# A change to a kernel

A Trainium2 kernel in raw Bass. Each change is traced through the code before it is run; then its result is given, and at the end why.

## The inputs

From the reference program:

~~~python
kernel_name = 'mk_adaln_d1_jaxref_r8_50c447'
~~~

The reference program's inputs, by name, type and shape:

~~~text
L0_attn_x: float32 [8, 256, 128]
L0_attn_W_dq: float32 [32, 128]
L0_attn_W_uq: float32 [128, 32]
L0_attn_W_dkv: float32 [32, 128]
L0_attn_W_uk: float32 [128, 32]
L0_attn_W_uv: float32 [128, 32]
L0_attn_W_o: float32 [128, 128]
L0_ffn_router_w: float32 [128, 8]
L0_ffn_expert_bias: float32 [8]
L0_ffn_w1: float32 [8, 128, 128]
L0_ffn_w2: float32 [8, 128, 128]
L0_ffn_w3: float32 [8, 128, 128]
L0_ffn_sw1: float32 [128, 128]
L0_ffn_sw2: float32 [128, 128]
L0_ffn_sw3: float32 [128, 128]
L0_c: float32 [8, 128]
L0_wmod: float32 [128, 768]
~~~

## The kernel

This version passes the check below. Parts that the changes do not touch are left out, as marked.

~~~python
import concourse.bass as bass
import concourse.mybir as mybir
from contextlib import ExitStack
F32 = mybir.dt.float32
BF16 = mybir.dt.bfloat16
ALU = mybir.AluOpType
ACT = mybir.ActivationFunctionType
AX = mybir.AxisListType
B, T, C = 8, 256, 128
NH, HS = 16, 8
E, X = 8, 9
TI = T // 128
PARTS = 3
ROWS = PARTS * PARTS * HS
MROWS = ROWS + PARTS
SPAN = NH * T
RING = 4
UNITS = 12
GROUPS = NH // 4
# ... lines 20 to 31 stand in the diff
def wait(eng, sem, value):
    if not (isinstance(value, int) and value <= 0):
        eng.wait_ge(sem, value)
def alone(eng):
    eng.nop(nofuse=True)
def cols(b, width, start=0, n=None):
    return bass.ds(b * width + start, width if n is None else n)
# ... lines 39 to 52 stand in the diff
    with ctx:
        def sb(name, shape, dt=F32):
            return ctx.enter_context(nc.sbuf_tensor(name, shape, dt))
        def sem(name):
            return ctx.enter_context(nc.semaphore(name))
        qk_dram = nc.dram_tensor("qk_parts", (B, 2, PARTS, HS * NH, T), BF16, kind="Internal").ap()
        ident = sb("ident", [128, 128])
# ... lines 60 to 71 left out
        wm = sb("wm", [C, 6 * C])
        mod = sb("mod", [C, 4, B])
        gate_att = sb("gate_att", [128, B * C])
        gate_ffn = sb("gate_ffn", [128, B * C])
        router = sb("router", [C, E]); bias = sb("bias", [128, E])
        w_up = sb("w_up", [C, X, 2, C]); w_down = sb("w_down", [C, X, C])
        x_sb = sb("x_sb", [128, B * TI * C]); x2_sb = sb("x2_sb", [128, B * TI * C])
        v_sb = sb("v_sb", [128, B * TI * C])
# ... lines 80 to 85 left out
        xn = [sb(f"xn{n}", [128, TI, C]) for n in (1, 2)]
# ... lines 87 to 93 left out
        probs = sb("probs", [128, 6, 512])
        v_ones = sb("v_ones", [128, TI, NH, 32])
        yT = sb("yT", [128, 2, T])
        y_rec = sb("y_rec", [128, TI, 4]); y = sb("y", [128, TI, NH, HS])
        y_gated = sb("y_gated", [128, TI, C])
        r_max = sb("r_max", [128, TI]); r_in = sb("r_in", [128, TI, E]); r_exp = sb("r_exp", [128, TI, E])
        r_sum = sb("r_sum", [128, TI]); r_rec = sb("r_rec", [128, TI]); score = sb("score", [128, TI, E])
        biased = sb("biased", [128, TI, E]); above = sb("above", [128, TI, E, E])
        ahead = sb("ahead", [128, TI, E, E])
# ... lines 103 to 109 stand in the diff
        names = """ld_small ld_c ld_x ld_up ld_down ld_ones k_ident k_mask k_rest k_fill
            t_setup e_setup t_gate e_gate m_tanh m_sig m_silu m_wide gs_step ga_done
            ln1_stats ln1_mv ln1_ve ln1_rstd ln1_norm xT_ready hT_ready qk_ready part1 rest1 part2 part3
            v_ready v_saved qk_stored stacked s1_ready s1_max m_part1 m_rest1 m_part2 m_rest2 m_part3
            mT_ready mT_saved m_stacked
# ... lines 115 to 121 stand in the diff
        @block.sync
        def _(sp):
            for dst, src in ((wuq, W_uq), (wo, W_o), (wdq, W_dq), (wuk, W_uk), (wuv, W_uv), (wdkv, W_dkv)):
                sp.dma_start(dst[:], src).then_inc(S["ld_small"], DMA)
            sp.dma_start(w_up[:, 0:E, 0, :], w1.rearrange("e d h -> d e h")).then_inc(S["ld_up"], DMA)
            sp.dma_start(w_up[:, 0:E, 1, :], w3.rearrange("e d h -> d e h")).then_inc(S["ld_up"], DMA)
            sp.dma_start(w_up[:, E, 0, :], sw1).then_inc(S["ld_up"], DMA)
            sp.dma_start(w_up[:, E, 1, :], sw3).then_inc(S["ld_up"], DMA)
            sp.dma_start(w_down[:, 0:E, :], w2.rearrange("e h d -> h e d")).then_inc(S["ld_down"], DMA)
            sp.dma_start(w_down[:, E, :], sw2).then_inc(S["ld_down"], DMA)
# ... lines 132 to 140 stand in the diff
                    sp.wait_ge(S["qk_stored"], b * DMA + DMA)
                    wait(sp, S["s2_ready"], (b - RING + 1) * UNITS)
                    for i in range(PARTS):
                        src = qk_dram[bass.ds(b, 1), 0, i].rearrange("b (d h) t -> (b d) (h t)", d=HS)
                        sp.dma_start(q_stack[24 * i:24 * i + 24, ring(b)],
                                     src.unsqueeze(0).to_broadcast([PARTS, HS, SPAN])).then_inc(S["stacked"], DMA)
# ... lines 147 to 154 stand in the diff
            over_slots(sp, slot)
            sp.wait_ge(S["stored"], B * DMA)
        @block.gpsimd
        def _(pool):
            g = nc.gpsimd
            g.memset(ident[:], 0.0).then_inc(S["k_ident"], 1)
# ... lines 161 to 178 left out
            def inv_std(n, b):
                pool.wait_ge(S[f"ln{n}_mv"], at(b, 1))
                alone(pool)
                g.tensor_scalar(var_eps[n - 1][:], mean_var[n - 1][:, :, 1], EPS, None, ALU.add)\
                 .then_inc(S[f"ln{n}_ve"], 1)
                pool.wait_ge(S[f"ln{n}_ve"], at(b, 1))
                wait(pool, S[f"ln{n}_norm"], b)
                g.tensor_tensor(rstd[n - 1][:], var_eps[n - 1][:], neg_half[:], ALU.pow)\
                 .then_inc(S[f"ln{n}_rstd"], 1)
            def mask(b, u):
                pool.wait_ge(S["s2_exp"], at(b, UNITS, u))
                alone(pool)
                buf = probs[:, u % 6, :]
                v = buf.rearrange("k (h q) -> k h q", h=4) if u % 3 == 2 else \
                    buf.rearrange("k (h q) -> k h q", h=2)[:, :, 0:128]
# ... lines 194 to 227 stand in the diff
                        alone(pool)
                        g.tensor_scalar(mx_parts[:, 0], m, -1.0, None, ALU.mult).then_inc(S["m_part1"], 1)
# ... lines 230 to 237 left out
                         .then_inc(S["m_rest2"], 1)
                        pool.wait_ge(S["m_rest2"], at(b, 1))
# ... lines 240 to 247 stand in the diff
        def _(act):
            a = nc.scalar
            act.dma_start(c_sb[:], c).then_inc(S["ld_c"], DMA)
            act.dma_start(wm[:], wmod).then_inc(S["ld_c"], DMA)
            for n in range(4):
                k = B * TI // 4
                act.dma_start(x_sb[:, n * k * C:(n + 1) * k * C].rearrange("p (i c) -> p i c", c=C),
                              x.rearrange("b (i p) c -> p (b i) c", p=128)[:, n * k:(n + 1) * k, :])\
                   .then_inc(S["ld_x"], DMA)
            act.dma_start(router[:], router_w).then_inc(S["ld_c"], DMA)
            act.dma_start(bias[:], expert_bias.unsqueeze(0).to_broadcast([128, E])).then_inc(S["ld_c"], DMA)
            act.wait_ge(S["e_setup"], 1)
            a.activation(c_tanh[:], cT[:], ACT.Tanh, scale=0.5).then_inc(S["m_tanh"], 1)
            def exps(b, u):
# ... lines 262 to 320 stand in the diff
                         .then_inc(S["mT_saved"], 1)
                        act.wait_ge(S["mT_saved"], at(b, 1))
                        act.dma_start(q_stack[ROWS:MROWS, ring(b)], mx_rows[:, :]).then_inc(S["m_stacked"], DMA)
# ... lines 324 to 326 left out
        def _(dve):
# ... lines 328 to 340 left out
            v.tensor_scalar(c_sig[:], c_tanh[:], 1.0, 0.5, ALU.add, ALU.mult).then_inc(S["m_sig"], 1)
            dve.wait_ge(S["m_sig"], 1)
            v.tensor_tensor(c_silu[:], c_sig[:], cT[:], ALU.mult).then_inc(S["m_silu"], 1)
# ... lines 344 to 346 left out
            v.tensor_copy(w_vT[:], bank[3][:, 128:256]).then_inc(S["e_setup"], 1)
            dve.wait_ge(S["m_silu"], 1)
            v.tensor_copy(c_wide[:], c_silu[:].unsqueeze(2).to_broadcast([C, B, C])).then_inc(S["m_wide"], 1)
            dve.wait_ge(S["t_setup"], 5)
# ... lines 351 to 358 stand in the diff
                    dve.wait_ge(S["t_gate"], n + 1)
                    wait(dve, S["ga_done"], n)
                    v.tensor_scalar(g_sign, bank[(3, 4, 5, 7)[n]][:], 0.0, 2.0 * f, ALU.is_ge, ALU.mult)
                    v.tensor_scalar(g_neg, bank[(3, 4, 5, 7)[n]][:], -1.0, None, ALU.mult)\
                     .then_inc(S["gs_step"], 1)
                    dve.wait_ge(S["gs_step"], 2 * n + 1)
                    v.scalar_tensor_tensor(g_abs, g_neg, 0.25, bank[(3, 4, 5, 7)[n]][:], ALU.max, ALU.max)\
                     .then_inc(S["gs_step"], 1)
                    dve.wait_ge(S["gs_step"], 2 * n + 2)
                    v.scalar_tensor_tensor(dst, g_sign, -f, g_abs, ALU.add, ALU.mult)\
                     .then_inc(S["ga_done"], 1)
            def ln_stats(n, b, src):
                wait(dve, S[f"ln{n}_norm"], b)
                alone(dve)
                for i in range(TI):
                    last = v.bn_stats(stats[n - 1][:, i], src[:, cols(b, TI * C, i * C, C)])
                last.then_inc(S[f"ln{n}_stats"], 1)
                dve.wait_ge(S[f"ln{n}_stats"], at(b, 1))
                alone(dve)
                for i in range(TI):
                    last = v.bn_aggr(mean_var[n - 1][:, i], stats[n - 1][:, i])
                last.then_inc(S[f"ln{n}_mv"], 1)
            def ln_norm(n, b, src, used):
                dve.wait_ge(S[f"ln{n}_rstd"], at(b, 1))
                wait(dve, S[used], b)
                for i in range(TI):
                    last = v.tensor_scalar(xn[n - 1][:, i], src[:, cols(b, TI * C, i * C, C)],
                                           mean_var[n - 1][:, i, 0:1], rstd[n - 1][:, i:i + 1],
                                           ALU.subtract, ALU.mult)
                last.then_inc(S[f"ln{n}_norm"], 1)
            def row_max(b, u):
                dve.wait_ge(S["s1_ready"], at(b, UNITS, u))
                if u == 0:
                    wait(dve, S["m_part3"], b)
                if u < 4:
                    dst, n = mx[:, 4 * u:4 * u + 4, 0], 4
                else:
                    dst, n = mx[:, 2 * (u - 4):2 * (u - 4) + 2, 1], 2
# ... lines 397 to 418 stand in the diff
                step("r_scored", b, v.tensor_tensor(score[:], r_exp[:],
                                                    r_rec[:].unsqueeze(2).to_broadcast([128, TI, E]), ALU.mult))
                step("r_biased", b, v.tensor_tensor(biased[:], score[:],
# ... lines 422 to 426 left out
                step("r_tied", b, v.tensor_tensor(equal[:], equal[:],
                                                  earlier[:].unsqueeze(1).to_broadcast([128, TI, E, E]), ALU.mult))
                step("r_counted", b, v.tensor_tensor(above[:], above[:], equal[:], ALU.add))
                step("r_ranked", b, v.tensor_reduce(rank[:], above[:], AX.X, ALU.add))
# ... lines 431 to 497 stand in the diff
                                        gate_ffn[:, cols(b, C)].unsqueeze(1).to_broadcast([128, TI, C]),
                                        ALU.mult).then_inc(S["f_gated"], 1)
                        dve.wait_ge(S["f_gated"], at(b, 1))
# ... lines 501 to 508 stand in the diff
            mm, tr = nc.tensor.matmul, nc.tensor.transpose
            pe.wait_ge(S["k_ident"], 4)
            pe.wait_ge(S["ld_small"], 6 * DMA)
            pe.wait_ge(S["ld_c"], 4 * DMA)
            tr(bank[0][:, 0:B], c_sb[:], ident[0:B, 0:B])
            tr(bank[0][0:32, 128:256], wuq[:], ident[:])
            tr(bank[0][:, 256:384], wo[:], ident[:]).then_inc(S["t_setup"], 1)
# ... lines 516 to 518 left out
            mm(bank[1][0:32, 256:384], wuv[:], woT[:], start=True, stop=True).then_inc(S["t_setup"], 1)
            pe.wait_ge(S["e_setup"], 2)
            mm(bank[2][0:32, 0:128], wuk[:], w_q[:], start=True, stop=True).then_inc(S["t_setup"], 1)
            pe.wait_ge(S["e_setup"], 3)
            mm(bank[3][:, 0:128], wdkv[:], k_effT[:], start=True, stop=True)
            mm(bank[3][:, 128:256], wdkv[:], v_eff[:], start=True, stop=True).then_inc(S["t_setup"], 1)
            pe.wait_ge(S["m_silu"], 1)
            for n, s in enumerate((0, 1, 3, 4)):
# ... lines 527 to 540 stand in the diff
                    pe.wait_ge(S["stacked"], b * 4 * DMA + 4 * DMA)
                if u < 4:
                    mm(P_MAX[:], ident_bf[:], causal[:].rearrange("p h k -> p (h k)"), start=True, stop=False,
                       skip_group_check=True)
                    for j in range(4):
                        h = 4 * u + j
                        last = mm(P_MAX[:, j * 128:j * 128 + 128], q_stack[0:ROWS, ring(b, h * T, 128)],
                                  k_stack[0:ROWS, ring(b, h * T, 128)], start=False, stop=(j == 3),
                                  skip_group_check=True)
                else:
                    mm(P_MAX[:].rearrange("p (h k) -> p h k", h=2)[:, :, 128:256], ident_bf[:], causal[:, 0:2, :],
                       start=True, stop=False, skip_group_check=True)
                    for j in range(2):
                        h = 2 * (u - 4) + j
                        last = mm(P_MAX[:, j * T:j * T + T], q_stack[0:ROWS, ring(b, h * T + 128, 128)],
                                  k_stack[0:ROWS, ring(b, h * T, T)], start=False, stop=(j == 1),
                                  skip_group_check=True)
                last.then_inc(S["s1_ready"], 1)
            def exp_unit(b, u):
# ... lines 560 to 565 stand in the diff
                        h = 4 * g + 2 * r + j
                        last = mm(P_EXP[u % 2][:, j * T:j * T + T], k_stack[:, ring(b, h * T, 128)],
                                  q_stack[:, ring(b, h * T, T)], start=True, stop=True)
                else:
                    for j in range(4):
                        h = 4 * g + j
                        last = mm(P_EXP[u % 2][:, j * 128:j * 128 + 128],
                                  k_stack[:, ring(b, h * T + 128, 128)],
                                  q_stack[:, ring(b, h * T + 128, 128)], start=True, stop=True)
                last.then_inc(S["s2_ready"], 1)
            def probs_v(b, g):
# ... lines 577 to 587 stand in the diff
                       unit[:, j * 128:j * 128 + 128], start=True, stop=False, skip_group_check=True)
                for j in range(4):
                    unit = probs[:, (3 * g + j // 2) % 6, :]
                    last = mm(P_BACK[32 * j:32 * j + 32, 0:T], v_ones[:, 0, 4 * g + j, :],
                              unit[:, (j % 2) * T:(j % 2) * T + T], start=False, stop=True,
# ... lines 593 to 702 stand in the diff
        'L0_ffn_router_w', 'L0_ffn_expert_bias', 'L0_ffn_w1', 'L0_ffn_w2', 'L0_ffn_w3', 'L0_ffn_sw1', 'L0_ffn_sw2',
        'L0_ffn_sw3', 'L0_c', 'L0_wmod']
def kernel(**inputs):
# ... lines 706 to 710 left out
    for name in _INS:
        a = np.ascontiguousarray(inputs[name])
        arrays[f"in_{name}"] = a
        args.append(nc.dram_tensor(f"in_{name}", a.shape, mybir.dt.from_np(a.dtype), kind="ExternalInput").ap())
# ... lines 715 to 717 left out
~~~

## The check

Each version is built for the chip and then run in the instruction-level simulator with its race detector on. The run must end, and the outputs must be finite and agree with the reference within bounds. A version can fail by a data race, a semaphore race, a deadlock, NaN or inf, wrong values, a read of memory that it has not written, or a refusal by the build. The simulator fills memory that was never written with NaN and refuses most reads of bytes that still belong to an earlier tile. The race detector takes semaphore waits and drains, with what follows from them, as order. Queue order serves between TensorE's matmuls and transposes, except in the row-tile case below; on another engine it does not order a compute instruction's write after an earlier compute instruction's read, whatever the distance. It also counts as data races, when nothing orders them, two engines on one PSUM bank and 32-partition quadrant, reads included; two matmuls from different row tiles of one tiling mode into one bank and quadrant; and two Pool instructions in which different Q7 cores both read or both write the same 16 partitions, the cores being counted from each operand's start partition. A wait on an engine's compute instruction covers its earlier compute instructions. Most reads of SBUF or PSUM bytes last written under another tensor's name are refused, padding included.

## Change 1, to the kernel above

~~~diff
--- before.py
+++ after.py
@@ -20,12 +20,20 @@
 SCALE = float(HS) ** -0.5
 EPS = 1e-5
 MASKED = -1.0e38
-STEPS = 15
-HEADS_IN = (2, 3, 5, 6)
-HEADS_OUT = (3, 4, 6, 7)
-UP = 3
-FIRST, LAST = -3, B
-STEADY = range(2, B - 3)
+STEPS = 12
+LN1, X_T, QK, V = 0, 2, 3, 4
+MAX = 8
+M_SPLIT, M_T = 20, 22
+EXP = 24
+PV, Y_T = EXP + 4, EXP + 5
+RES = Y_T + 10
+LN2, H_T, ROUTE = RES + 1, RES + 2, RES + 3
+GW = ROUTE + 2
+UP = GW + 1
+HID, DOWN = UP + 1, UP + 2
+OUT = DOWN + X
+SLOTS = B + OUT // STEPS
+STEADY = range(OUT // STEPS + 1, B)
 DMA = 16
 def at(b, per, k=0):
     return b * per + k + 1
@@ -39,14 +47,33 @@
 def ring(b, start=0, n=SPAN):
     return bass.ds((b % RING) * SPAN + start, n)
 def over_slots(eng, slot):
-    def stages(t):
-        return [0 <= t + d < B for d in (3, 2, 1, 0, -1)]
-    for t in range(FIRST, STEADY.start):
-        slot(t, *stages(t))
+    for t in range(0, STEADY.start):
+        slot(t)
     with eng.Fori(STEADY.start, STEADY.stop) as t:
-        slot(t, True, True, True, True, True)
-    for t in range(STEADY.stop, LAST + 1):
-        slot(t, *stages(t))
+        slot(t)
+    for t in range(STEADY.stop, SLOTS):
+        slot(t)
+def due(t, s, first, count=1, every=1):
+    for k in range(count):
+        slots, step = divmod(first + k * every, STEPS)
+        b = t - slots
+        if step == s and (not isinstance(b, int) or 0 <= b < B):
+            yield b, k
+def wait_turn(pe, turns, me, b):
+    order = list(turns)
+    step = turns[me][0]
+    found = []
+    for name, (at_step, sem, per, k) in turns.items():
+        before = step - at_step - (order.index(name) >= order.index(me))
+        back = before // STEPS
+        if isinstance(b, int):
+            back = min(back, B - 1 - b)
+            if b + back < 0:
+                continue
+        found.append((back * STEPS + at_step, order.index(name), back, sem, per, k))
+    if found:
+        _, _, back, sem, per, k = max(found)
+        pe.wait_ge(sem, at(b + back, per, k))
 def build(nc, x, W_dq, W_uq, W_dkv, W_uk, W_uv, W_o, router_w, expert_bias,
           w1, w2, w3, sw1, sw2, sw3, c, wmod, out):
     ctx = ExitStack()
@@ -103,7 +130,7 @@
         equal = sb("equal", [128, TI, E, E]); rank = sb("rank", [128, TI, E]); gates = sb("gates", [128, TI, E])
         gates_wide = sb("gates_wide", [128, E, T])
         g_sign, g_neg, g_abs = probs[:, 0, :], probs[:, 1, :], probs[:, 2, :]
-        g_tanh = sb("g_tanh", [128, 2, T]); act_g = sb("act_g", [128, 2, T]); hidden = sb("hidden", [128, 2, T])
+        g_tanh = sb("g_tanh", [128, 2, T]); h_gated = sb("h_gated", [C, 2, T]); act_g = sb("act_g", [128, 2, T]); hidden = sb("hidden", [128, 2, T])
         f_out = sb("f_out", [128, TI, C]); o_sb = sb("o_sb", [128, TI, C])
         bank = [ctx.enter_context(nc.psum_tensor(f"bank{i}", [128, 512], F32)) for i in range(8)]
         P_MAX, P_EXP, P_UP, P_ACC, P_FRONT, P_BACK = bank[0], bank[1:3], bank[3:5], bank[5], bank[6], bank[7]
@@ -115,7 +142,7 @@
             v_placed s2_ready s2_exp s2_masked pv_ready yT_saved ytr_ready y_recip y_norm y_gate x2_ready
             ln2_stats ln2_mv ln2_ve ln2_rstd ln2_norm h2x_ready h2T_ready r_ready r_maxed r_shifted r_exped
             r_summed r_inv r_score r_biased r_ahead r_above r_equal r_tied r_counted r_ranked r_scored gates_ready
-            gw_ready gw_saved up_ready tanhed silued gated hid_ready down_ready f_gated o_ready stored"""
+            gw_ready gw_saved up_ready tanhed silued hg_ready hid_ready down_ready f_gated o_ready stored"""
         S = {n: sem(n) for n in names.split()}
         block = ctx.enter_context(nc.Block())
         N_SETUP = 4
@@ -132,9 +159,8 @@
             sp.wait_ge(S["k_fill"], 1)
             for b in range(RING):
                 sp.dma_start(k_stack[ROWS:MROWS, b * SPAN:(b + 1) * SPAN], ones_rows[:, :]).then_inc(S["ld_ones"], DMA)
-            def slot(t, LN, A, Bs, Cs, D):
-                if A:
-                    b = t + 2
+            def slot(t):
+                for b, _ in due(t, V, V):
                     sp.wait_ge(S["part3"], at(b, 1))
                     sp.dma_start(qk_dram[bass.ds(b, 1)].rearrange("b s i r t -> r (b s i) t"),
                                  qk_parts[:].rearrange("r s i t -> r (s i) t")).then_inc(S["qk_stored"], DMA)
@@ -147,8 +173,7 @@
                     src = qk_dram[bass.ds(b, 1), 1].rearrange("b i (d h) t -> (b i d) (h t)", d=HS)
                     sp.dma_start(k_stack[0:ROWS, ring(b)],
                                  src.unsqueeze(0).to_broadcast([PARTS, PARTS * HS, SPAN])).then_inc(S["stacked"], DMA)
-                if D:
-                    b = t - 1
+                for b, _ in due(t, OUT % STEPS, OUT):
                     sp.wait_ge(S["o_ready"], at(b, 1))
                     sp.dma_start(out[bass.ds(b, 1)].rearrange("b (i p) c -> p (b i) c", p=128), o_sb[:, :, :])\
                       .then_inc(S["stored"], DMA)
@@ -194,34 +219,29 @@
                 g.affine_select(out=v, in_=v, compare_op=ALU.is_ge, fill=0.0, base=0,
                                 pattern=[[0, 4 if u % 3 == 2 else 2], [1, 128]], channel_multiplier=-1)\
                  .then_inc(S["s2_masked"], 1)
-            def slot(t, LN, A, Bs, Cs, D):
-                if Cs:
-                    pool.wait_ge(S["v_saved"], at(t, 1))
-                    wait(pool, S["pv_ready"], t * GROUPS)
-                    alone(pool)
-                    g.tensor_copy(v_ones[:, :, :, 0:HS],
-                                  v_sb[:, cols(t, TI * C)].rearrange("p (i h d) -> p i h d", i=TI, h=NH))\
-                     .then_inc(S["v_placed"], 1)
+            def slot(t):
                 for s in range(STEPS):
-                    if Cs and s < 6:
-                        mask(t, 2 * s)
-                    if D and 1 <= s - UP < X:
-                        b, n = t - 1, s - UP
-                        pool.wait_ge(S["silued"], at(b, X, n))
-                        pool.wait_ge(S["gw_saved"], at(b, 4, (n - 1) // 2))
-                        g.tensor_tensor(act_g[:, n % 2, :], act_g[:, n % 2, :], gates_wide[:, n - 1, :], ALU.mult)\
-                         .then_inc(S["gated"], 1)
-                    if Cs and s < 6:
-                        mask(t, 2 * s + 1)
-                    if LN and s == 10:
-                        inv_std(1, t + 3)
-                    if A and s == 3:
-                        b = t + 2
+                    for b, _ in due(t, s, EXP):
+                        pool.wait_ge(S["v_saved"], at(b, 1))
+                        wait(pool, S["pv_ready"], b * GROUPS)
+                        alone(pool)
+                        g.tensor_copy(v_ones[:, :, :, 0:HS],
+                                      v_sb[:, cols(b, TI * C)].rearrange("p (i h d) -> p i h d", i=TI, h=NH))\
+                         .then_inc(S["v_placed"], 1)
+                    for b, u in due(t, s, EXP, UNITS):
+                        mask(b, u)
+                    for b, k in due(t, s, UP, E):
+                        pool.wait_ge(S["gw_saved"], at(b, 4, k // 2))
+                        wait(pool, S["up_ready"], at(b, X, k - 1))
+                        g.tensor_tensor(h_gated[:, k % 2, :], h2T[:], gates_wide[:, k, :], ALU.mult)\
+                         .then_inc(S["hg_ready"], 1)
+                    for b, _ in due(t, s, LN1):
+                        inv_std(1, b)
+                    for b, _ in due(t, s, V):
                         pool.wait_ge(S["part2"], at(b, 1))
                         g.tensor_tensor(qk_parts[:, :, 2, :], qk_rest[:], qk_parts[:, :, 1, :], ALU.subtract)\
                          .then_inc(S["part3"], 1)
-                    if Bs and s == 7:
-                        b = t + 1
+                    for b, _ in due(t, s, M_SPLIT):
                         m = mx[:].rearrange("p h i -> p (h i)")
                         pool.wait_ge(S["s1_max"], at(b, UNITS, UNITS - 1))
                         wait(pool, S["mT_ready"], b)
@@ -240,8 +260,8 @@
                         alone(pool)
                         g.tensor_scalar(mx_parts[:, 2], mx_rest[:, 1], -1.0, None, ALU.mult)\
                          .then_inc(S["m_part3"], 1)
-                    if Cs and s == 8:
-                        inv_std(2, t)
+                    for b, _ in due(t, s, RES):
+                        inv_std(2, b)
             pool.wait_ge(S["ld_c"], 4 * DMA)
             over_slots(pool, slot)
         @block.scalar
@@ -262,59 +282,49 @@
                 act.wait_ge(S["s2_ready"], at(b, UNITS, u))
                 wait(act, S["pv_ready"], at(b, GROUPS, (u - 6) // 3))
                 a.activation(probs[:, u % 6, :], P_EXP[u % 2][:], ACT.Exp, scale=SCALE).then_inc(S["s2_exp"], 1)
-            def slot(t, LN, A, Bs, Cs, D):
+            def slot(t):
                 for s in range(STEPS):
-                    if Cs and s < 6:
-                        exps(t, 2 * s)
-                    if D and s == 0:
-                        b = t - 1
-                        act.wait_ge(S["h2x_ready"], at(b, 1))
-                        wait(act, S["up_ready"], b * X)
-                        a.activation(h2T[:], P_BACK[:, 0:T], ACT.Identity, bias=mod[:, 2, bass.ds(b, 1)],
-                                     scale=mod[:, 3, bass.ds(b, 1)]).then_inc(S["h2T_ready"], 1)
-                    if D and s == 1:
-                        b = t - 1
-                        act.wait_ge(S["r_shifted"], at(b, 1))
-                        wait(act, S["r_scored"], b)
-                        a.activation(r_exp[:], r_in[:], ACT.Exp).then_inc(S["r_exped"], 1)
-                    if D and 0 <= s - UP < X:
-                        b, n = t - 1, s - UP
+                    for b, u in due(t, s, EXP, UNITS):
+                        exps(b, u)
+                    for b, n in due(t, s, UP, X):
                         act.wait_ge(S["up_ready"], at(b, X, n))
                         wait(act, S["silued"], at(b, X, n - 2))
                         a.activation(g_tanh[:, n % 2, :], P_UP[n % 2][:, 0:T], ACT.Tanh, scale=0.5)\
                          .then_inc(S["tanhed"], 1)
-                    if D and 4 <= s < 8:
-                        b, p = t - 1, s - 4
+                    for b, _ in due(t, s, H_T):
+                        act.wait_ge(S["h2x_ready"], at(b, 1))
+                        wait(act, S["up_ready"], b * X)
+                        wait(act, S["hg_ready"], b * E)
+                        a.activation(h2T[:], P_BACK[:, 0:T], ACT.Identity, bias=mod[:, 2, bass.ds(b, 1)],
+                                     scale=mod[:, 3, bass.ds(b, 1)]).then_inc(S["h2T_ready"], 1)
+                    for b, _ in due(t, s, ROUTE):
+                        act.wait_ge(S["r_shifted"], at(b, 1))
+                        wait(act, S["r_scored"], b)
+                        a.activation(r_exp[:], r_in[:], ACT.Exp).then_inc(S["r_exped"], 1)
+                    for b, p in due(t, s, GW, 4, 2):
                         act.wait_ge(S["gw_ready"], at(b, 4, p))
-                        wait(act, S["gated"], b * E)
+                        wait(act, S["hg_ready"], b * E)
                         a.activation(gates_wide[:, 2 * p:2 * p + 2, :],
                                      P_FRONT[:].rearrange("p (e t) -> p e t", e=2), ACT.Copy)\
                          .then_inc(S["gw_saved"], 1)
-                    if Cs and s < 6:
-                        exps(t, 2 * s + 1)
-                    if Cs and s in HEADS_IN:
-                        g = HEADS_IN.index(s)
-                        act.wait_ge(S["pv_ready"], at(t, GROUPS, g))
-                        wait(act, S["ytr_ready"], at(t, GROUPS, g - 2))
+                    for b, g in due(t, s, PV, GROUPS, 3):
+                        act.wait_ge(S["pv_ready"], at(b, GROUPS, g))
+                        wait(act, S["ytr_ready"], at(b, GROUPS, g - 2))
                         a.activation(yT[:, g % 2, :], P_BACK[:, 0:T], ACT.Copy).then_inc(S["yT_saved"], 1)
-                    if A and s == 1:
-                        b = t + 2
+                    for b, _ in due(t, s, X_T):
                         act.wait_ge(S["xT_ready"], at(b, 1))
                         wait(act, S["v_ready"], b)
                         a.activation(hT[:], P_FRONT[:, 0:T], ACT.Identity, bias=mod[:, 0, bass.ds(b, 1)],
                                      scale=mod[:, 1, bass.ds(b, 1)]).then_inc(S["hT_ready"], 1)
-                    if A and s == 2:
-                        b = t + 2
+                    for b, _ in due(t, s, QK):
                         act.wait_ge(S["qk_ready"], at(b, 1))
                         wait(act, S["qk_stored"], b * DMA)
                         a.activation(qk_parts[:, :, 0, :], P_FRONT[:].rearrange("p (s t) -> p s t", s=2), ACT.Copy)\
                          .then_inc(S["part1"], 1)
-                    if A and s == 3:
-                        b = t + 2
+                    for b, _ in due(t, s, V):
                         act.wait_ge(S["rest1"], at(b, 1))
                         a.activation(qk_parts[:, :, 1, :], qk_rest[:], ACT.Copy).then_inc(S["part2"], 1)
-                    if Bs and s == 8:
-                        b = t + 1
+                    for b, _ in due(t, s, M_T):
                         act.wait_ge(S["mT_ready"], at(b, 1))
                         wait(act, S["m_stacked"], b * DMA)
                         a.activation(mx_rows[:], P_FRONT[0:96, 0:64].bitcast(BF16), ACT.Copy)\
@@ -351,8 +361,8 @@
             for n, plus in enumerate((0.0, 1.0, 0.0, 1.0)):
                 last = v.tensor_scalar(mod[:, n], bank[4][:, n * B:n * B + B], plus, None, ALU.add)
             last.then_inc(S["e_setup"], 1)
-            def gate_tables():
-                for n in range(4):
+            def gate_table(which):
+                for n in which:
                     half = n % 2
                     dst = (gate_att if n < 2 else gate_ffn)[:, half * 512:half * 512 + 512]
                     f = 1.0 if n < 2 else 0.5
@@ -397,22 +407,20 @@
                 v.tensor_reduce(dst, P_MAX[:].rearrange("p (h k) -> p h k", h=n), AX.X, ALU.max)\
                  .then_inc(S["s1_max"], 1)
             def hidden_of(b, n):
-                if n == 0:
-                    dve.wait_ge(S["silued"], at(b, X, 0))
-                else:
-                    dve.wait_ge(S["gated"], at(b, E, n - 1))
+                dve.wait_ge(S["silued"], at(b, X, n))
                 wait(dve, S["down_ready"], at(b, X, n - 2))
                 v.tensor_tensor(hidden[:, n % 2, :], P_UP[n % 2][:, T:2 * T], act_g[:, n % 2, :], ALU.mult)\
                  .then_inc(S["hid_ready"], 1)
             def step(sem_name, b, instruction):
                 instruction.then_inc(S[sem_name], 1)
                 dve.wait_ge(S[sem_name], at(b, 1))
-            def route(b):
+            def shift_logits(b):
                 src = P_BACK[:, 0:TI * E].rearrange("p (i e) -> p i e", i=TI)
                 dve.wait_ge(S["r_ready"], at(b, 1))
                 step("r_maxed", b, v.tensor_reduce(r_max[:], src, AX.X, ALU.max))
                 v.tensor_tensor(r_in[:], src, r_max[:].unsqueeze(2).to_broadcast([128, TI, E]),
                                 ALU.subtract).then_inc(S["r_shifted"], 1)
+            def choose(b):
                 dve.wait_ge(S["r_exped"], at(b, 1))
                 step("r_summed", b, v.tensor_reduce(r_sum[:], r_exp[:], AX.X, ALU.add))
                 step("r_inv", b, v.reciprocal(r_rec[:], r_sum[:]))
@@ -431,67 +439,61 @@
                 wait(dve, S["gw_ready"], b * 4)
                 v.scalar_tensor_tensor(gates[:], rank[:], 1.5, score[:], ALU.is_lt, ALU.mult)\
                  .then_inc(S["gates_ready"], 1)
-            def slot(t, LN, A, Bs, Cs, D):
+            def slot(t):
                 for s in range(STEPS):
-                    if Bs and s < 6:
-                        row_max(t + 1, 2 * s)
-                    if D and 0 <= s - UP < X:
-                        b, n = t - 1, s - UP
+                    for b, u in due(t, s, MAX, UNITS):
+                        row_max(b, u)
+                    for b, n in due(t, s, HID, X):
+                        hidden_of(b, n)
+                    for b, n in due(t, s, UP, X):
                         dve.wait_ge(S["tanhed"], at(b, X, n))
                         wait(dve, S["hid_ready"], at(b, X, n - 2))
                         v.scalar_tensor_tensor(act_g[:, n % 2, :], g_tanh[:, n % 2, :], 1.0,
                                                P_UP[n % 2][:, 0:T], ALU.add, ALU.mult)\
                          .then_inc(S["silued"], 1)
-                    if Bs and s < 6:
-                        row_max(t + 1, 2 * s + 1)
-                    if D and s == 1:
-                        route(t - 1)
-                    if D and 1 <= s - UP <= X:
-                        hidden_of(t - 1, s - UP - 1)
-                    if LN and s == 10:
-                        b = t + 3
-                        dve.wait_ge(S["ld_x"], 4 * DMA)
-                        ln_stats(1, b, x_sb)
-                    if LN and s == 11:
-                        ln_norm(1, t + 3, x_sb, "xT_ready")
-                    if Cs and s in HEADS_OUT:
-                        g = HEADS_OUT.index(s)
-                        src = P_BACK[:, 0:T].rearrange("p (i h r) -> p i h r", i=TI, h=4)
-                        dve.wait_ge(S["ytr_ready"], at(t, GROUPS, g))
-                        wait(dve, S["y_norm"], at(t, GROUPS, g - 1))
-                        v.reciprocal(y_rec[:], src[:, :, :, HS]).then_inc(S["y_recip"], 1)
-                        dve.wait_ge(S["y_recip"], at(t, GROUPS, g))
-                        if g == 0:
-                            wait(dve, S["y_gate"], t)
-                        v.tensor_tensor(y[:, :, 4 * g:4 * g + 4, :], src[:, :, :, 0:HS],
-                                        y_rec[:].unsqueeze(3).to_broadcast([128, TI, 4, HS]), ALU.mult)\
-                         .then_inc(S["y_norm"], 1)
-                    if A and s == 2:
-                        b = t + 2
+                    for b, _ in due(t, s, QK):
                         dve.wait_ge(S["part1"], at(b, 1))
                         wait(dve, S["part3"], b)
                         v.tensor_tensor(qk_rest[:], P_FRONT[:].rearrange("p (s t) -> p s t", s=2),
                                         qk_parts[:, :, 0, :], ALU.subtract).then_inc(S["rest1"], 1)
-                    if A and s == 3:
-                        b = t + 2
+                    for b, _ in due(t, s, V):
                         dve.wait_ge(S["v_ready"], at(b, 1))
                         v.tensor_copy(v_sb[:, cols(b, TI * C)], P_FRONT[:, 0:TI * C]).then_inc(S["v_saved"], 1)
-                    if Cs and s == 8:
-                        dve.wait_ge(S["y_norm"], at(t, GROUPS, GROUPS - 1))
-                        wait(dve, S["x2_ready"], t)
+                    for b, g in due(t, s, Y_T, GROUPS, 3):
+                        src = P_BACK[:, 0:T].rearrange("p (i h r) -> p i h r", i=TI, h=4)
+                        dve.wait_ge(S["ytr_ready"], at(b, GROUPS, g))
+                        wait(dve, S["y_norm"], at(b, GROUPS, g - 1))
+                        v.reciprocal(y_rec[:], src[:, :, :, HS]).then_inc(S["y_recip"], 1)
+                        dve.wait_ge(S["y_recip"], at(b, GROUPS, g))
+                        if g == 0:
+                            wait(dve, S["y_gate"], b)
+                        v.tensor_tensor(y[:, :, 4 * g:4 * g + 4, :], src[:, :, :, 0:HS],
+                                        y_rec[:].unsqueeze(3).to_broadcast([128, TI, 4, HS]), ALU.mult)\
+                         .then_inc(S["y_norm"], 1)
+                    for b, _ in due(t, s, RES):
+                        dve.wait_ge(S["y_norm"], at(b, GROUPS, GROUPS - 1))
+                        wait(dve, S["x2_ready"], b)
                         v.tensor_tensor(y_gated[:], y[:].rearrange("p i h d -> p i (h d)"),
-                                        gate_att[:, cols(t, C)].unsqueeze(1).to_broadcast([128, TI, C]),
+                                        gate_att[:, cols(b, C)].unsqueeze(1).to_broadcast([128, TI, C]),
                                         ALU.mult).then_inc(S["y_gate"], 1)
-                        dve.wait_ge(S["y_gate"], at(t, 1))
-                        v.tensor_tensor(x2_sb[:, cols(t, TI * C)], x_sb[:, cols(t, TI * C)],
+                        dve.wait_ge(S["y_gate"], at(b, 1))
+                        v.tensor_tensor(x2_sb[:, cols(b, TI * C)], x_sb[:, cols(b, TI * C)],
                                         y_gated[:].rearrange("p i c -> p (i c)"), ALU.add)\
                          .then_inc(S["x2_ready"], 1)
-                        dve.wait_ge(S["x2_ready"], at(t, 1))
-                        ln_stats(2, t, x2_sb)
-                    if Cs and s == 9:
-                        ln_norm(2, t, x2_sb, "h2x_ready")
-                    if D and s == STEPS - 1:
-                        b = t - 1
+                        dve.wait_ge(S["x2_ready"], at(b, 1))
+                        ln_stats(2, b, x2_sb)
+                    for b, _ in due(t, s, LN2):
+                        ln_norm(2, b, x2_sb, "h2x_ready")
+                    for b, _ in due(t, s, ROUTE):
+                        shift_logits(b)
+                    for b, _ in due(t, s, ROUTE + 1):
+                        choose(b)
+                    for b, _ in due(t, s, LN1):
+                        dve.wait_ge(S["ld_x"], 4 * DMA)
+                        ln_stats(1, b, x_sb)
+                    for b, _ in due(t, s, LN1 + 1):
+                        ln_norm(1, b, x_sb, "xT_ready")
+                    for b, _ in due(t, s, OUT):
                         dve.wait_ge(S["down_ready"], at(b, X, X - 1))
                         wait(dve, S["o_ready"], b)
                         v.tensor_tensor(f_out[:], P_ACC[:, 0:TI * C].rearrange("p (i c) -> p i c", i=TI),
@@ -501,8 +503,8 @@
                         wait(dve, S["stored"], b * DMA)
                         v.tensor_tensor(o_sb[:].rearrange("p i c -> p (i c)"), f_out[:].rearrange("p i c -> p (i c)"),
                                         x2_sb[:, cols(b, TI * C)], ALU.add).then_inc(S["o_ready"], 1)
-                if isinstance(t, int) and t == FIRST + 1:
-                    gate_tables()
+                    if isinstance(t, int) and t == 1 and s % 3 == 1:
+                        gate_table([s // 3])
             over_slots(dve, slot)
         @block.tensor
         def _(pe):
@@ -527,14 +529,19 @@
                 last = mm(bank[4][:, n * B:n * B + B], wm[:, s * C:(s + 1) * C], c_silu[:], start=True, stop=True)
             last.then_inc(S["t_setup"], 1)
             pe.wait_ge(S["e_setup"], N_SETUP + 1)
-            def gate_tables():
+            def gate_table(n):
                 pe.wait_ge(S["m_wide"], 1)
-                for n in range(4):
-                    s = 2 if n < 2 else 5
-                    for k in range(4):
-                        last = mm(bank[(3, 4, 5, 7)[n]][:, k * C:(k + 1) * C], c_wide[:, 4 * (n % 2) + k, :],
-                                  wm[:, s * C:(s + 1) * C], start=True, stop=True)
-                    last.then_inc(S["t_gate"], 1)
+                s = 2 if n < 2 else 5
+                for k in range(4):
+                    last = mm(bank[(3, 4, 5, 7)[n]][:, k * C:(k + 1) * C], c_wide[:, 4 * (n % 2) + k, :],
+                              wm[:, s * C:(s + 1) * C], start=True, stop=True)
+                last.then_inc(S["t_gate"], 1)
+            front = {**{f"gates{p}": (GW + 2 * p, S["gw_saved"], 4, p) for p in range(4)},
+                     "x": (X_T, S["hT_ready"], 1, 0), "qk": (QK, S["rest1"], 1, 0), "v": (V, S["v_saved"], 1, 0),
+                     "m": (M_T, S["mT_saved"], 1, 0)}
+            back = {**{f"pv{g}": (PV + 3 * g, S["yT_saved"], GROUPS, g) for g in range(GROUPS)},
+                    **{f"y{g}": (Y_T + 3 * g, S["y_norm"], GROUPS, g) for g in range(GROUPS)},
+                    "h": (H_T, S["h2T_ready"], 1, 0), "logits": (ROUTE, S["r_shifted"], 1, 0)}
             def max_unit(b, u):
                 wait(pe, S["s1_max"], b * UNITS + u)
                 if u == 0:
@@ -560,6 +567,8 @@
                 wait(pe, S["s2_exp"], b * UNITS + u - 1)
                 if u == 0:
                     pe.wait_ge(S["m_stacked"], b * DMA + DMA)
+                    if isinstance(b, int) and b == 0:
+                        pe.wait_ge(S["ld_ones"], RING * DMA)
                 g, r = divmod(u, 3)
                 if r < 2:
                     for j in range(2):
@@ -577,11 +586,9 @@
                 pe.wait_ge(S["s2_masked"], at(b, UNITS, 3 * g + 2))
                 if g == 0:
                     pe.wait_ge(S["v_placed"], at(b, 1))
-                    wait(pe, S["r_shifted"], b)
-                elif g == 2:
-                    pe.wait_ge(S["y_norm"], at(b, GROUPS, 1))
-                else:
-                    pe.wait_ge(S["yT_saved"], at(b, GROUPS, g - 1))
+                    if isinstance(b, int) and b == 0:
+                        pe.wait_ge(S["ga_done"], 4)
+                wait_turn(pe, back, f"pv{g}", b)
                 for j in range(4):
                     unit = probs[:, (3 * g + 2) % 6, :]
                     mm(P_BACK[32 * j:32 * j + 32, 128:T], v_ones[:, 1, 4 * g + j, :],
@@ -593,110 +600,87 @@
                               skip_group_check=True)
                 last.then_inc(S["pv_ready"], 1)
             def y_back(b, g):
-                pe.wait_ge(S["yT_saved"], at(b, GROUPS, g | 1))
-                if g % 2:
-                    pe.wait_ge(S["y_norm"], at(b, GROUPS, g - 1))
+                pe.wait_ge(S["yT_saved"], at(b, GROUPS, g))
+                wait_turn(pe, back, f"y{g}", b)
                 for i in range(TI):
                     last = tr(P_BACK[:, i * 128:i * 128 + 128], yT[:, g % 2, i * 128:i * 128 + 128], ident[:])
                 last.then_inc(S["ytr_ready"], 1)
-            def slot(t, LN, A, Bs, Cs, D):
+            def slot(t):
                 for s in range(STEPS):
-                    if Cs and s < 6:
-                        exp_unit(t, 2 * s)
-                    if Bs and s < 6:
-                        max_unit(t + 1, 2 * s)
-                    if D and s == 0:
-                        b = t - 1
-                        pe.wait_ge(S["ln2_norm"], at(b, 1))
-                        for i in range(TI):
-                            last = tr(P_BACK[:, i * 128:i * 128 + 128], xn[1][:, i, :], ident[:])
-                        last.then_inc(S["h2x_ready"], 1)
-                    if D and s == 1:
-                        b = t - 1
-                        pe.wait_ge(S["h2T_ready"], at(b, 1))
-                        for i in range(TI):
-                            last = mm(P_BACK[:, i * E:i * E + E], h2T[:, i * 128:i * 128 + 128], router[:],
-                                      start=True, stop=True)
-                        last.then_inc(S["r_ready"], 1)
-                    if D and 0 <= s - UP < X:
-                        b, n = t - 1, s - UP
+                    for b, u in due(t, s, EXP, UNITS):
+                        exp_unit(b, u)
+                    for b, n in due(t, s, UP, X):
                         e = (n - 1) % X
+                        if isinstance(b, int) and b == 0:
+                            pe.wait_ge(S["ld_up"], 4 * DMA)
                         wait(pe, S["hid_ready"], at(b, X, n - 2))
-                        for k in range(2):
-                            last = mm(P_UP[n % 2][:, k * T:k * T + T], w_up[:, e, k, :], h2T[:],
-                                      start=True, stop=True)
-                        last.then_inc(S["up_ready"], 1)
-                    if Cs and s < 6:
-                        exp_unit(t, 2 * s + 1)
-                    if Bs and s < 6:
-                        max_unit(t + 1, 2 * s + 1)
-                    if D and 4 <= s < 8:
-                        b, p = t - 1, s - 4
-                        if p == 0:
-                            pe.wait_ge(S["gates_ready"], at(b, 1))
-                            if A:
-                                pe.wait_ge(S["v_saved"], at(t + 2, 1))
-                            else:
-                                pe.wait_ge(S["mT_saved"], min(t + 1, B))
-                        wait(pe, S["gw_saved"], at(b, 4, p - 1))
+                        mm(P_UP[n % 2][:, 0:T], w_up[:, e, 0, :], h2T[:], start=True, stop=True)
+                        if n:
+                            pe.wait_ge(S["hg_ready"], at(b, E, n - 1))
+                        mm(P_UP[n % 2][:, T:2 * T], w_up[:, e, 1, :], h_gated[:, (n - 1) % 2, :] if n else h2T[:],
+                           start=True, stop=True).then_inc(S["up_ready"], 1)
+                    for b, u in due(t, s, MAX, UNITS):
+                        max_unit(b, u)
+                    for b, p in due(t, s, GW, 4, 2):
+                        pe.wait_ge(S["gates_ready"], at(b, 1))
+                        wait_turn(pe, front, f"gates{p}", b)
                         for k in range(2):
                             for i in range(TI):
                                 last = tr(P_FRONT[:, k * T + i * 128:k * T + i * 128 + 128],
                                           gates[:, i, 2 * p + k:2 * p + k + 1].to_broadcast([128, 128]),
                                           ident[:])
                         last.then_inc(S["gw_ready"], 1)
-                    if A and s == 1:
-                        b = t + 2
+                    for b, _ in due(t, s, X_T):
                         pe.wait_ge(S["ln1_norm"], at(b, 1))
-                        wait(pe, S["v_saved"], b)
-                        wait(pe, S["mT_saved"], b - 1)
+                        wait_turn(pe, front, "x", b)
                         for i in range(TI):
                             last = tr(P_FRONT[:, i * 128:i * 128 + 128], xn[0][:, i, :], ident[:])
                         last.then_inc(S["xT_ready"], 1)
-                    if A and s == 2:
-                        b = t + 2
+                    for b, _ in due(t, s, QK):
                         pe.wait_ge(S["hT_ready"], at(b, 1))
                         mm(P_FRONT[:, 0:T], w_qT[:], hT[:], start=True, stop=True)
                         mm(P_FRONT[:, T:2 * T], w_kT[:], hT[:], start=True, stop=True).then_inc(S["qk_ready"], 1)
-                    if A and s == 3:
-                        b = t + 2
-                        pe.wait_ge(S["rest1"], at(b, 1))
+                    for b, _ in due(t, s, V):
+                        wait_turn(pe, front, "v", b)
                         for i in range(TI):
                             last = mm(P_FRONT[:, i * C:i * C + C], hT[:, i * 128:i * 128 + 128], w_vT[:],
                                       start=True, stop=True)
                         last.then_inc(S["v_ready"], 1)
-                    if D and 0 <= s - UP - 2 < X:
-                        b, n = t - 1, s - UP - 2
+                    for b, n in due(t, s, DOWN, X):
                         e = (n - 1) % X
                         pe.wait_ge(S["hid_ready"], at(b, X, n))
                         if n == 0:
                             wait(pe, S["f_gated"], b)
+                            if isinstance(b, int) and b == 0:
+                                pe.wait_ge(S["ld_down"], 2 * DMA)
                         for i in range(TI):
                             last = mm(P_ACC[:, i * C:i * C + C], hidden[:, n % 2, i * 128:i * 128 + 128],
                                       w_down[:, e, :], start=(n == 0 and i == 0), stop=(n == X - 1),
                                       skip_group_check=True)
                         last.then_inc(S["down_ready"], 1)
-                    if Cs and s in HEADS_IN:
-                        probs_v(t, HEADS_IN.index(s))
-                    if Cs and s in HEADS_OUT:
-                        y_back(t, HEADS_OUT.index(s))
-                    if Bs and s == 8:
-                        b = t + 1
+                    for b, g in due(t, s, PV, GROUPS, 3):
+                        probs_v(b, g)
+                    for b, g in due(t, s, Y_T, GROUPS, 3):
+                        y_back(b, g)
+                    for b, _ in due(t, s, H_T):
+                        pe.wait_ge(S["ln2_norm"], at(b, 1))
+                        wait_turn(pe, back, "h", b)
+                        for i in range(TI):
+                            last = tr(P_BACK[:, i * 128:i * 128 + 128], xn[1][:, i, :], ident[:])
+                        last.then_inc(S["h2x_ready"], 1)
+                    for b, _ in due(t, s, ROUTE):
+                        pe.wait_ge(S["h2T_ready"], at(b, 1))
+                        for i in range(TI):
+                            last = mm(P_BACK[:, i * E:i * E + E], h2T[:, i * 128:i * 128 + 128], router[:],
+                                      start=True, stop=True)
+                        last.then_inc(S["r_ready"], 1)
+                    for b, _ in due(t, s, M_T):
                         pe.wait_ge(S["m_part3"], at(b, 1))
-                        if A:
-                            pe.wait_ge(S["v_saved"], at(b + 1, 1))
-                        if D:
-                            pe.wait_ge(S["gw_saved"], at(t - 1, 4, 3))
+                        wait_turn(pe, front, "m", b)
                         tr(P_FRONT[0:96, 0:64].bitcast(BF16), mx_parts[:].rearrange("p i m -> p (i m)"),
                            ident_bf[:]).then_inc(S["mT_ready"], 1)
-                if isinstance(t, int) and t == FIRST + 1:
-                    gate_tables()
-                if isinstance(t, int) and t == FIRST + 2:
-                    pe.wait_ge(S["ga_done"], 4)
-                    pe.wait_ge(S["k_mask"], 2)
-                    pe.wait_ge(S["ld_ones"], RING * DMA)
-                    pe.wait_ge(S["ld_up"], 4 * DMA)
-                    pe.wait_ge(S["ld_down"], 2 * DMA)
+                    if isinstance(t, int) and t == 1 and s % 3 == 1:
+                        gate_table(s // 3)
             pe.wait_ge(S["k_mask"], 2)
             over_slots(pe, slot)
 _INS = ['L0_attn_x', 'L0_attn_W_dq', 'L0_attn_W_uq', 'L0_attn_W_dkv', 'L0_attn_W_uk', 'L0_attn_W_uv', 'L0_attn_W_o',
~~~

### Trace

1. Hunks in order.
- Constants: STEPS=12; LN1 0, X_T 2, QK 3, V 4, MAX 8..19, M_SPLIT 20, M_T 22, EXP 24..35, PV 28/31/34/37, Y_T 29/32/35/38, RES 39, LN2 40, H_T 41, ROUTE 42, GW 44/46/48/50, UP 45..53, HID 46..54, DOWN 47..55, OUT 56; SLOTS=12; STEADY=range(5, 8).
- `over_slots`, `due`, `wait_turn`: batch selection, and turn waits on P_FRONT and P_BACK.
- Buffers and names: `h_gated` is new; semaphore `gated` becomes `hg_ready`.
- SP: the slots for the store and stack DMAs.
- Pool: `v_placed`, masks, the gate product moved onto h2T, `inv_std`, `part3`, the max split.
- ACT: all stages regrouped; h2T and gates_wide wait on `hg_ready`.
- DVE: `gate_table` one table at a time, `hidden_of`, route split in two, stages reordered.
- PE: `gate_table(n)`, dicts front/back, `ld_ones` at exp unit 0, `ga_done` at pv0, the second up matmul reads h_gated, `ld_up` and `ld_down` moved.

2. Loop bounds. For t=5..7 the slot offsets 0..4 give b=1..7, all valid. The last OUT is b=7 at t=11, s=8. `range(8, 12)` reaches it, so every batch is stored.

3. Does `wait_turn` pick the true predecessor? "gates0" at 44: v has back=(44-4-1)//12=3, key 40, the largest, so it waits `v_saved` of b+3. "m" at 22: gates1 has back -2, key 22, and PE issues GW before M_T in that step. "x" at 2: gates3 has back=(2-50)//12=-4, key 2, also issued earlier in the step. Ties follow PE order, and no batch is invented at either end because of the `min` and the `continue`. P_FRONT is chained.

4. Is the odd X=9 a hazard on P_UP[0]? UP n=0 of batch b waits only `hid_ready` 9b-1, while n=8 of b-1 used the same bank. DOWN n=8 of b-1 stands at step 43+12b, before UP at 45+12b, and PE waits there for `hid_ready` 9b. Through `up_ready` and `tanhed` this also covers g_tanh, act_g and hidden.

5. h_gated: Pool writes slot k%2 after `up_ready` at(b,9,k-1), so the reader n=k-1 of that slot is finished. PE reads after `hg_ready` at(b,8,n-1). h2T reaches Pool through `gw_saved`, which ACT raises after its h2T write. Scaling h2T before w3 gives the same product as scaling act_g. Operands are SBUF only, legal for Pool.

6. Where did the `ga_done` wait go? Formerly PE waited `ga_done` 4 before any exp unit. Now it stands in `probs_v`, g=0, b=0, step 28. The tables use `g_sign, g_neg, g_abs = probs[:, 0, :], probs[:, 1, :], probs[:, 2, :]`. DVE runs `gate_table([s // 3])` at t=1, s=1,4,7,10, that is steps 13, 16, 19, 22, at the end of each step. The P_BACK bank is protected by the step 28 wait. The SBUF scratch needs its own answer.

7. First exp: ACT step 24, `exps(0, 0)` writes all of probs[:, 0, :]. Its waits are `s2_ready` 1, and `pv_ready` at(0,4,-2), which is negative and skipped. So only the PE chain can order it after gate_table 3 on DVE.
- PE exp_unit(0,0), step 24: the s2_exp wait is skipped; it waits `m_stacked` 16 and `ld_ones`.
- `m_stacked`(0) comes from ACT after `mT_ready`; PE M_T(0), step 22, waits `m_part3` and turn "m", which is `v_saved` of b=1 (DVE step 16). `m_part3` rests on `s1_max` 12, which is row_max(0,11), DVE step 19.
- PE step 23: max_unit(1,3) waits `s1_max` 15, reached by row_max(1,2), DVE step 22.
In DVE step 22, row_max is issued first and gate_table 3 last. Thus 15 does not cover g_sign's write nor the final read `v.scalar_tensor_tensor(dst, g_sign, -f, g_abs, ...)`. PE max_unit(1,4), which waits 16 and would cover it, follows exp_unit(0,0) in step 24.

8. Could ACT learn of it otherwise? ACT's own last DVE wait is `rest1` of b=1 at step 16; LN1 for b=2 is after. PE's own gate matmul being complete says nothing about the DVE reads. So ACT's write of probs[:, 0] and DVE's write and read of the same bytes have no order. probs[:, 1] is safe: exp_unit(0,1) at step 25 follows the wait for `s1_max` 16, issued on DVE after table 3. The DMA delay may separate them in time, but it is not a wait.

9. Other waits, for cycles. Pool v_placed(b), step 24+12b, waits `pv_ready` 4b, whose last unit pv3 of b-1 is PE step 25+12b. Is PE free to get there? For b=1 (Pool step 36, PE step 37) there is no UP work, and the masks of b=0 are done at step 35, so it goes through.

10. For b=2: Pool step 48 waits `pv_ready` 8, raised by pv3 of b=1 at PE step 49. In PE step 49 UP comes before PV: n=4 of b=0 waits `hg_ready` 4. Pool raises 4 with k=3 of b=0 at step 48, behind v_placed(2) on its own queue; up to step 47 only k=0..2 gave 3. PE waits for Pool and Pool for PE: a certain stop, if the run gets that far.

11. probs reuse: exps u=6 waits pv0, and u=0 of the next batch waits pv2 of the former. x2_sb and v_sb have a range per batch. These hold.

12. Weighing. Two faults stand on printed lines. The unordered use of probs[:, 0, :] by DVE table 3 and ACT exp(0,0) lies at steps 22 to 24; the Pool/PE cycle lies at steps 48 and 49. A detector working from waits meets the first well before the cycle stops the run, and it holds on every schedule. The forecast is a data race, with the deadlock as the alternative if races are reported only after a finished run.

Verdict before the run: it fails with a data race (chance of passing: 2 in 100).

### Result

The version failed with a data race.

~~~text
RaceCondition: Single-core race (core 0)
WRITE(probs) without proper synchronization with prior op WRITE(probs) which is DVE instruction #60, but this WRITE is only synchronized with DVE instructions through #59.
Prior Instruction I-1731 : DVE TensorScalarPtr wait:S[ga_done]>=3 out=[dt.float32@probs_set:[[3072, 128], [1, 512]]] in=[dt.float32@bank7_set:[[512, 128], [1, 512]], 0, 1] op0=AluOpType.is_ge reverse0=False op1=AluOpType.mult reverse1=False apply_transpose=False is_tensor_scalar_addr=False is_scalar_tensor_tensor=False is_tensor_tensor_scan=False negate_second_output=False 
Current Instruction I-878 : ACT Activation wait:S[s2_ready]>=1 out=[dt.float32@probs_set:[[3072, 128], [1, 512]]] in=[dt.float32@bank1_set:[[512, 128], [1, 512]], 0, 0.3535533905932738, 0] func=ActivationFunctionType.Exp  update:S[s2_exp]++1
~~~

## Trying a fix

Steps 7 and 8 found this race: DVE #60, I-1731, is table 3's `g_sign` write behind `ga_done` 3; ACT I-878, behind `s2_ready` 1, is `exps(0, 0)`, synchronized only through #59. Step 10's Pool/PE cycle at `v_placed` is mended in the same patch.

~~~diff
--- before.py
+++ after.py
@@ -222,5 +222,5 @@
             def slot(t):
                 for s in range(STEPS):
-                    for b, _ in due(t, s, EXP):
+                    for b, _ in due(t, s, EXP + 2):
                         pool.wait_ge(S["v_saved"], at(b, 1))
                         wait(pool, S["pv_ready"], b * GROUPS)
@@ -570,4 +570,5 @@
                     if isinstance(b, int) and b == 0:
                         pe.wait_ge(S["ld_ones"], RING * DMA)
+                        pe.wait_ge(S["ga_done"], 4)
                 g, r = divmod(u, 3)
                 if r < 2:
~~~

`ga_done` 4 before `exp_unit(0, 0)` reaches ACT through `s2_ready` 1 and covers all three scratch slices; the last table stands at step 22, so no cycle arises. `v_placed` now stands at step 26, after pv3 of the former batch at PE step 25 and before pv0 at step 28, and the gate products that PE step 25 needs lie before it. The left-out lines and a third hidden fault remain the risk. Chance of passing: 85 in 100.

The patched version passed the check.

The run confirms that the race is gone and that the whole run ends with matching outputs; the patched version was not run on a chip. No run had the `ga_done` hunk without the `EXP + 2` hunk, so the run does not prove the latter needed. The patch cures the race, but holds PE's exp matmul as well as ACT's write until table 3 ends, giving up that overlap. The `ga_done` wait in `probs_v` is now redundant.

## Why change 1 failed

The check's rule decides: only waits and drains order two engines. The Trainium skill's overview ("Trainium Architecture — The Big Picture") likewise calls unsynchronised access to one memory a real hazard. Before the change, PE waited `ga_done` 4 at the end of slot `FIRST + 2`, ahead of any exp unit. On a chip an early exp could corrupt `gate_ffn`, or a late `g_sign` write the probabilities; the stack DMA's delay may hide it.

The trace in hindsight. The forecast of a data race was right, and by the reported cause. Steps 7 and 8 decided it, and both hold on a recount.

Step 10's second fault was not reached in the failing run, but the code bears it out. The patched version lacks that cycle: `due(t, s, EXP + 2)` puts the copy for b=2 at Pool step 50, behind the gate product of step 48 and after pv3 of b=1 at PE step 49. Step 12's doubt about which fault is reported first is settled.

To carry over. When a setup phase that borrows a main-loop buffer as scratch is spread into the loop and its completion wait moves, check the buffer's first loop writer, not only the PSUM bank's, for a wait covering the last setup instruction. A wait on a neighbour issued just before it on the same engine does not cover it.
